# A change to a kernel

A Trainium2 kernel in raw Bass. Each change is traced through the code before it is run; then its result is given, and at the end why.

## The inputs

From the reference program:

~~~python
kernel_name = 'mk_metaformer_d2_conv_nchw384_2a48f6'
~~~

The reference program's inputs, by name, type and shape:

~~~text
x: float32 [8, 384, 32, 32]
L0_conv_in_proj_w: float32 [1536, 384]
L0_conv_conv_w: float32 [768, 3]
L0_conv_conv_b: float32 [768]
L0_conv_x_proj_w: float32 [56, 768]
L0_conv_dt_proj_w: float32 [768, 24]
L0_conv_dt_proj_b: float32 [768]
L0_conv_A_log: float32 [768, 16]
L0_conv_D: float32 [768]
L0_conv_out_proj_w: float32 [384, 768]
L0_ffn_W1: float32 [1536, 384]
L0_ffn_b1: float32 [1536]
L0_ffn_W2: float32 [384, 1536]
L0_ffn_b2: float32 [384]
L1_conv_offset: float32 [48, 2]
L1_ffn_W1: float32 [1536, 384]
L1_ffn_b1: float32 [1536]
L1_ffn_W2: float32 [384, 1536]
L1_ffn_b2: float32 [384]
~~~

## The kernel

This version passes the check below. Parts that the changes do not touch are left out, as marked.

~~~python
import concourse.bass as bass
from concourse import mybir
from contextlib import ExitStack
F32 = mybir.dt.float32
BF16 = mybir.dt.bfloat16
F32R = mybir.dt.float32r
ALU = mybir.AluOpType
ACT = mybir.ActivationFunctionType
AX = mybir.AxisListType
P = 128
B, DM, HW = 8, 384, 1024
CT = DM // P
DI = 2 * DM
KT = DI // P
NS = 16
DTR = (DM + 15) // 16
T = 512
NCHUNK = B * HW // T
STEPS = KT * NS
BC = 2 * NS
SLOTS = 12
BANKS = 4
BX, BY, BZ = 0, 1, 2
XROWS, XBC = 64, 32
GROUP = 4
POOL_N, POOL_LAG = (0, 1, 2, 4, 5, 7, 9, 10), 5
PE_N, TURN_N, SCALE_AHEAD, SCALED = (5, 7, 11, 13, 14, 15), (11, 13), 5, 2
SUM_AT = (4, 4, 8, 5, 10, 9, 10, 12, 11, 12, 15, 14, 13, 14, 15, 15)
COPY_Y, TURN_Y_AT, GATED_Y_AT = 5, (29, 38, 56, 73, 81, 1), (33, 42, 60, 76, 85, 2)
Y_IN = (BX, BZ, BY, BX, BX, BZ)
OUT_AT, OUT_PER = (0, 3, 11), (3, 3, 1)
OUT_IN, RES_AT = (BX, BY, BX), (13, 14, 22)
LAST_OUT_IN, EARLY_OUT_AT, LATE_OUT_AT = (BX, BY, BZ), (88, 82, 84), (89, 90, 91)
X_SUM_AT = 86
MEAN_AT, CENTER_AT, SQUARE_AT, VAR_AT, RSTD_AT, SCALE_AT = 18, 21, 25, 25, 31, 28
GATE_AT, GATE_IN = (20, 22, 37, 49, 62, 70), (BX, BZ, BY, BX, BY, BZ)
IN_AT, IN_IN = (28, 33, 34, 39, 45, 47), (BY, BZ, BX, BX, BY, BZ)
# ... lines 38 to 47 stand in the diff
TURN_B_AT, COPY_B_AT = 80, 90
DIAG_AT = (91, 94, 4, 9, 2, 7)
HALO_AT = 20
def later(c, first=0):
    return not isinstance(c, int) or c > first
def by_pool(c, q):
    k, n = q // NS, q % NS
    return len(POOL_N) * (KT * c + k) + len([m for m in POOL_N if m <= n])
def by_vector(c, q):
    k, n = q // NS, q % NS
    return (NS - len(POOL_N)) * (KT * c + k) + len([m for m in range(n + 1) if m not in POOL_N])
def by_drive(c, q):
    k, n = q // NS, q % NS
    return (NS - len(PE_N)) * (KT * c + k) + len([m for m in range(n + 1) if m not in PE_N])
def by_pe(c, q):
    k, n = q // NS, q % NS
    return len(PE_N) * (KT * c + k) + len([m for m in PE_N if m <= n])
def diag_n():
    return [n for n in PE_N if n not in TURN_N]
def diag_order():
    return sorted(range(len(diag_n())), key=lambda i: ((DIAG_AT[PE_N.index(diag_n()[i])] + NS) % STEPS, i))
def by_turn(c, q):
    k, n = q // NS, q % NS
    return len(TURN_N) * (KT * c + k) + TURN_N.index(n)
def by_sum(s, n):
    return s - n + sorted(range(NS), key=lambda m: (SUM_AT[m], m)).index(n) + 1
def out_at(m, k):
    return OUT_AT[m] + k // OUT_PER[m] + (m == 0 and k == KT - 1)
def b_row(n):
    return len([m for m in range(n) if m not in PE_N])
def b_rows(j):
    return [n for n in range(GROUP * j, GROUP * (j + 1)) if n not in PE_N]
class Lead:
    def __init__(self, nc, ctx):
        def sb(name, shape):
            return ctx.enter_context(nc.sbuf_tensor(f"{name}_lead", shape, F32))
        def sem(name):
            return ctx.enter_context(nc.semaphore(f"{name}_lead"))
        self.wsum, self.wmean = sb("wsum", [P, 2, GROUPS]), sb("wmean", [P, 2, GROUPS])
        self.one, self.eps = sb("one", [P, 1]), sb("eps", [P, 1])
# ... lines 88 to 92 left out
        at += CT * HW * 4
        self.w2 = nc.alloc_sbuf_tensor_at("w2", [P, MT, DM], F32R, offset=at)
        self.raw2 = nc.alloc_sbuf_tensor_at("raw2", [P, MT, DM], F32, offset=at)
        self.w1_in = [sem(f"w1_in{q}") for q in range(GROUPS)]
        self.x_first = [sem(f"x_first{h}") for h in range(HALVES)]
        self.w2_in, self.x_summed, self.x_stored = sem("w2_in"), sem("x_summed"), sem("x_stored")
        self.mean_full, self.centered, self.squared, self.var_full = (
            sem("mean_full"), sem("centered"), sem("squared"), sem("var_full"))
        self.ln_read, self.rstd_done, self.normed = sem("ln_read"), sem("rstd_done"), sem("normed")
        self.summed, self.sums_full, self.means_done, self.signed1 = (
            sem("summed"), sem("sums_full"), sem("means_done"), sem("signed1"))
def mixer(nc, x, x1, bc, in_wT, conv_w, conv_b, xp_wT, dt_wT, dt_b, A_log, D, out_wT, lead, W1T, W2T):
    with ExitStack() as ctx:
        def sb(name, shape, dt=F32):
            return ctx.enter_context(nc.sbuf_tensor(name, shape, dt))
        def bank(name):
            return ctx.enter_context(nc.psum_tensor(name, [P, T], F32))
        def sem(name):
            return ctx.enter_context(nc.semaphore(name))
        w_in = sb("w_in", [P, CT, 2 * DI])
        xn = sb("xn", [P, 2, CT, T])
        u = [sb("u0", [P, KT, T])]
        acc = sb("acc", [P, 3, T])
        xres = sb("xres", [P, CT, T])
        u.append(sb("u1", [P, KT, T]))
        w_out = sb("w_out", [P, KT, DM])
        w_x = sb("w_x", [P, KT, XROWS])
        w_dt = sb("w_dt", [DTR, DI])
        cw = sb("cw", [P, KT, 3])
        cb = sb("cb", [P, KT])
        dtb = sb("dtb", [P, KT])
        dskip = sb("dskip", [P, KT])
        aneg = sb("aneg", [P, KT, NS])
        ident = sb("ident", [P, P])
        mean_w = sb("mean_w", [P, 1])
        diag_d = sb("diag_d", [P, KT, P])
        eps_c = sb("eps_c", [P, 1])
        halo = sb("halo", [P, KT, 2])
        halo_mid = sb("halo_mid", [P, KT, 1])
# ... lines 132 to 138 stand in the diff
        b_t = sb("b_t", [P, 2, T // P, NS])
        diag_b = sb("diag_b", [P, len(diag_n()), T])
        dbu_t = sb("dbu_t", [P, SCALED, T])
        b_rep = sb("b_rep", [P, NS - len(PE_N), T])
        c_rep = sb("c_rep", [P, NS, T])
        slot = sb("slot", [P, SLOTS, T])
        carry = sb("carry", [P, STEPS])
        gate = sb("gate", [P, 2, T])
        yt = sb("yt", [P, T])
        state = ctx.enter_context(nc.psum_tensor("state", [P, BANKS, T], F32))
        ysum = bank("ysum")
        pg = [bank("px"), bank("py"), bank("pz")]
        px, py, pz = pg
# ... lines 152 to 158 stand in the diff
            sem("gap_set"), sem("consts"), sem("const_step"), sem("a_set"), sem("a_exp"), sem("diag_set"))
        halo_in, halo_step, halo_set = sem("halo_in"), sem("halo_step"), sem("halo_set")
        x_loaded = [sem("x_loaded0"), sem("x_loaded1")]
        xres_loaded, x_stored = sem("xres_loaded"), lead.x_stored
        mean_full, centered, squared, var_full = sem("mean_full"), sem("centered"), sem("squared"), sem("var_full")
        ln_done, rstd_done, normed = sem("ln_done"), sem("rstd_done"), sem("normed")
        in_full, in_read, conv_part, conv_done = sem("in_full"), sem("in_read"), sem("conv_part"), sem("conv_done")
        u_done = sem("u_done")
# ... lines 167 to 173 stand in the diff
        exp_done, scan_done, mult_done, pool_mult_done = sem("exp_done"), sem("scan_done"), sem("mult_done"), sem("pool_mult_done")
        red_done, carried = sem("red_done"), sem("carried")
        yt_copied, y_full, gated = sem("yt_copied"), sem("y_full"), sem("gated")
        z_full, z_read = sem("z_full"), sem("z_read")
        out_full, res_done = sem("out_full"), sem("res_done")
        block = ctx.enter_context(nc.Block())
        assert CT == 3
        XV = x.rearrange("b (t p) s -> b p t s", p=P)
        X1V = x1.rearrange("b (t p) s -> b p t s", p=P)
        @block.sync
        def _(sp):
            sp.dma_start(xn[:, 0], XV[0, :, :, 0:T]).then_inc(x_loaded[0], 16)
            sp.dma_start(w_in[:, :, 0:DI], in_wT.rearrange("(t p) n -> p t n", p=P)[:, :, 0:DI]).then_inc(in_w_in, 16)
            for o, i in ((cw, conv_w), (aneg, A_log)):
                sp.dma_start(o[:], i.rearrange("(t p) j -> p t j", p=P)).then_inc(params_in, 16)
            for o, i in ((cb, conv_b), (dtb, dt_b), (dskip, D)):
                sp.dma_start(o[:], i.rearrange("(t p) -> p t", p=P), allow_slow_non_contiguous=True).then_inc(params_in, 16)
            xw = xp_wT.rearrange("(t p) n -> p t n", p=P)
            sp.dma_start(w_x[:, :, XBC:], xw[:, :, DTR:]).then_inc(x_w_in, 16)
            sp.dma_start(w_x[:, :, 0:DTR], xw[:, :, 0:DTR]).then_inc(x_w_in, 16)
            sp.dma_start(w_dt[:], dt_wT).then_inc(dt_w_in, 16)
            sp.dma_start(xn[:, 1], XV[0, :, :, T:]).then_inc(x_loaded[1], 16)
            sp.dma_start(w_in[:, :, DI:], in_wT.rearrange("(t p) n -> p t n", p=P)[:, :, DI:]).then_inc(gate_w_in, 16)
            sp.dma_start(w_out[:], out_wT.rearrange("(t p) n -> p t n", p=P)).then_inc(out_w_in, 16)
            def load_x(image, c, h):
                sp.wait_ge(z_full, KT * (c + 1))
                sp.dma_start(xn[:, h], XV[image, :, :, h * T:(h + 1) * T]).then_inc(x_loaded[h], 16)
            def load_res(b, h):
                c = 2 * b + h
                if not isinstance(c, int) or c < NCHUNK - 1:
                    sp.wait_ge(var_full, c + 2)
                else:
                    sp.wait_ge(x_stored, 16 * c)
                nc.sync.sem_inc(res_free, 1)
                sp.dma_start(xres[:], XV[b, :, :, h * T:(h + 1) * T]).then_inc(xres_loaded, 16)
            def store(b, h):
                c = 2 * b + h
                sp.wait_ge(res_done, CT * (c + 1))
                sp.dma_start(X1V[b, :, :, h * T:(h + 1) * T], xres[:]).then_inc(x_stored, 16)
            def spread_b(d, h, j):
# ... lines 214 to 220 left out
                if later(d):
# ... lines 222 to 224 left out
            def spread_c(d, h, j):
                n = GROUP * j
                if later(d):
# ... lines 228 to 241 left out
            def chunk(b, h, before, after, more):
# ... lines 243 to 248 left out
                if after:
# ... lines 250 to 258 left out
            sp.wait_ge(z_full, KT * NCHUNK)
# ... lines 260 to 266 left out
            sp.wait_ge(out_full, CT * (NCHUNK - 1))
# ... lines 268 to 271 left out
        def _(pe):
            mm = nc.tensor.matmul
            mean = mean_w[:, 0:1].broadcast_to([P, P])
            def norm_mean(d, h, image):
                pe.wait_ge(x_loaded[h], 16 * (image + 1))
                if later(d, 1):
                    pe.wait_ge(res_done, CT * (d - 2) + 2)
                if isinstance(d, int) and d == 1:
                    pe.wait_ge(dt_read, 2)
# ... lines 281 to 288 left out
            def in_proj(d, h, m):
                if m == 0:
                    pe.wait_ge(normed, d + 1)
                if m == 1 and later(d):
                    pe.wait_ge(u_copied, KT * (d - 1) + 3)
                if m == 2 and later(d):
# ... lines 295 to 297 left out
                if m == 4:
                    if later(d):
# ... lines 300 to 302 left out
                if m == 5:
                    if later(d):
# ... lines 305 to 307 left out
                for t in range(CT):
                    last = mm(pg[IN_IN[m]][:], w_in[:, t, m * P:(m + 1) * P], xn[:, h, t], start=t == 0, stop=t == CT - 1)
# ... lines 310 to 316 left out
            def dt_proj(d, m):
                if m == 0:
                    pe.wait_ge(xp_read, d + 1)
                    if later(d):
                        pe.wait_ge(z_read, KT * (d - 1) + 4)
                if m == 1 and later(d):
                    pe.wait_ge(gated, KT * (d - 1) + 3)
                if m == 2 and later(d):
                    pe.wait_ge(u_copied, KT * (d - 1) + 5)
                if m == 3:
                    pe.wait_ge(dt_read, KT * d + 1)
                if m == 4:
                    if later(d):
# ... lines 330 to 334 left out
                mm(pg[DT_IN[m]][:], w_dt[:, m * P:(m + 1) * P], xp[0:DTR, :], start=True, stop=True).then_inc(dt_full, 1)
            def gate_proj(c, h, k):
                more = not isinstance(c, int) or c < NCHUNK - 1
                if k == 0:
                    if later(c):
                        pe.wait_ge(res_done, CT * c)
                    else:
                        pe.wait_ge(dt_read, EARLY)
                if k == 1:
                    pe.wait_ge(dt_read, KT * c + 6)
# ... lines 345 to 354 left out
                if k == 4:
                    if more:
                        pe.wait_ge(dt_read, KT * (c + 1) + 2)
                    else:
                        pe.wait_ge(gated, KT * c + 3)
                if k == 5:
                    if more:
                        pe.wait_ge(dt_read, KT * (c + 1) + 3)
                    else:
                        pe.wait_ge(u_copied, KT * c + 5)
                for t in range(CT):
                    last = mm(pg[GATE_IN[k]][:], w_in[:, t, DI + k * P:DI + (k + 1) * P], xn[:, h, t], start=t == 0, stop=t == CT - 1)
                last.then_inc(z_full, 1)
            def out_proj(c, h, m, ks, banks=OUT_IN):
                for k in ks:
# ... lines 370 to 380 left out
                    mm(pg[banks[m]][:], w_out[:, k, m * P:(m + 1) * P], u[h][:, k], start=k == 0, stop=False)
                    if k == KT - 1:
                        pe.wait_ge(xres_loaded, 16 * (c + 1))
                        mm(pg[banks[m]][:], ident[:], xres[:, m], start=False, stop=True).then_inc(out_full, 1)
            def sum_state(c, k, n):
                first, final = by_sum(n, n) == 1, by_sum(n, n) == NS
                if first and later(KT * c + k):
# ... lines 388 to 392 left out
                for j in range(T // P):
                    cols = slice(j * P, (j + 1) * P)
                    last = mm(ysum[:, cols], slot[:, (NS * k + n) % SLOTS, cols], ident[:], start=first and j == 0,
                              stop=final, is_transpose=True, skip_group_check=True)
                last.then_inc(red_done, 1)
            def bank_free(q):
                if q % NS in POOL_N:
                    pe.wait_ge(scan_done, STEPS * (NCHUNK - 1) + q + 1)
                else:
                    pe.wait_ge(mult_done, by_vector(NCHUNK - 1, q))
            def lead_mean(h):
                bank_free(STEPS - BANKS + h)
                pe.wait_ge(lead.x_summed, 2)
                mm(norm_bank[h], mean, xs[:, h], start=True, stop=True).then_inc(lead.mean_full, 1)
# ... lines 407 to 416 left out
            def turn_y(c, h, k):
                more = not isinstance(c, int) or c < NCHUNK - 1
                y = pg[Y_IN[k]] if more or k < KT - 1 else late_y
# ... lines 420 to 432 left out
                if k == 3:
                    if more:
                        pe.wait_ge(dt_read, KT * (c + 1) + 4)
# ... lines 436 to 451 left out
            def turn_u(c, k):
# ... lines 453 to 455 left out
                if k == 1:
                    pe.wait_ge(dt_read, KT * c + 5)
# ... lines 458 to 461 left out
                if k == 4:
                    if not isinstance(c, int) or c < NCHUNK - 1:
# ... lines 464 to 472 left out
            def turn_b(d):
                if later(d):
                    pe.wait_ge(u_copied, KT * d)
                else:
                    pe.wait_ge(dt_read, 3)
# ... lines 478 to 482 left out
            def drive(b, h, q):
# ... lines 484 to 493 left out
                elif later(STEPS * c + q, BANKS - 1):
# ... lines 495 to 506 left out
            def scan(b, h, before, after):
                c = 2 * b + h
                d = c + 1
                for q in range(STEPS):
                    if not after and q == STEPS - 1:
# ... lines 512 to 518 left out
                    if (q + BANKS) % NS in PE_N:
                        if q + BANKS < STEPS:
                            drive(b, h, q + BANKS)
                        elif after:
                            drive(b + h, 1 - h, q + BANKS - STEPS)
                    for k in range(KT):
                        if q == TURN_U_AT[k] and (after or k > 0):
                            turn_u(c if k > 0 else d, k)
                    if after and q == TURN_B_AT:
# ... lines 528 to 536 left out
                    for k in range(KT):
                        if q == DT_AT[k] and (after or k >= EARLY):
                            dt_proj(d if k < EARLY else c, k)
                        if q == GATE_AT[k]:
                            gate_proj(c, h, k)
                        if after and q == IN_AT[k]:
                            in_proj(d, 1 - h, k)
                    if after and q == MEAN_AT:
                        norm_mean(d, 1 - h, b + h)
                    if after and q == VAR_AT:
                        norm_var(d)
                    if after and q == XP_AT:
                        x_proj(d, 1 - h)
                    if not after:
# ... lines 551 to 567 left out
            for m in range(EARLY):
# ... lines 569 to 576 left out
            for i in range(0, NCHUNK // 2 - 1):
# ... lines 578 to 580 left out
            for n in sorted(range(NS), key=lambda m: (SUM_AT[m], m)):
                if SUM_AT[n] >= NS:
                    sum_state(NCHUNK - 1, KT - 1, n)
            lead_mean(1)
            turn_y(NCHUNK - 1, 1, KT - 1)
            lead_var(0)
            lead_var(1)
            out_proj(NCHUNK - 1, 1, 0, (KT - 1,), LAST_OUT_IN)
            out_proj(NCHUNK - 1, 1, 1, (KT - 1,), LAST_OUT_IN)
            lead_total()
            out_proj(NCHUNK - 1, 1, 2, (KT - 1,), LAST_OUT_IN)
        @block.scalar
        def _(act):
            af = nc.scalar.activation
            def norm_square(d, h):
                act.wait_ge(centered, d + 1)
                if later(d, 1):
                    act.wait_ge(x_stored, 16 * (d - 1))
                af(sq[:], xn[:, h], ACT.Square).then_inc(squared, 1)
            def norm_rstd(d):
                act.wait_ge(var_full, d + 1)
                af(py[:], py[:], ACT.Ln, bias=eps_c[:, 0:1]).then_inc(ln_done, 1)
                act.wait_ge(ln_done, d + 1)
                af(py[:], py[:], ACT.Exp, scale=-0.5).then_inc(rstd_done, 1)
            def conv_in(d, h, m, image):
                act.wait_ge(in_full, KT * d + m + 1)
                if later(KT * d + m, 2):
                    act.wait_ge(u_done, KT * d + m - 2)
                j = m % 3
                ps = pg[IN_IN[m]]
                if h == 0:
                    if m == 0 and later(d):
                        act.wait_ge(halo_set, image + 1)
                    af(halo[:, m], ps[:, T - 2:], ACT.Copy).then_inc(halo_in, 1)
                    af(acc[:, j], ps[:], ACT.Identity, bias=cb[:, m:m + 1], scale=cw[:, m, 2:3]).then_inc(in_read, 1)
                else:
                    if m == 0:
                        act.wait_ge(halo_set, image + 1)
                    for col in range(2):
                        af(acc[:, j, col:col + 1], ps[:, col:col + 1], ACT.Identity, bias=halo_bias[:, m, col:col + 1],
                           scale=cw[:, m, 2:3])
                    af(acc[:, j, 2:], ps[:, 2:], ACT.Identity, bias=cb[:, m:m + 1], scale=cw[:, m, 2:3]).then_inc(in_read, 1)
            def conv_silu(d, h, m):
                act.wait_ge(conv_done, KT * d + m + 1)
                if m == 0 and later(d, 1):
                    act.wait_ge(out_full, CT * (d - 1))
                af(u[h][:, m], acc[:, m % 3], ACT.Silu).then_inc(u_done, 1)
            def copy_xp(d):
                act.wait_ge(xp_full, d + 1)
                if later(d):
                    act.wait_ge(bc_stored, 16 * d)
                    act.wait_ge(dt_full, KT * d)
                    act.wait_ge(b_turned, d)
                af(xp[0:XROWS, :], pz[0:XROWS, :], ACT.Copy).then_inc(xp_read, 1)
            def store_bc(d, h):
                act.wait_ge(xp_read, d + 1)
# ... lines 637 to 653 stand in the diff
                    act.wait_ge(gated, KT * c + k - 1)
                af(gate[:, k % 2], pg[GATE_IN[k]][:], ACT.Silu).then_inc(z_read, 1)
            def decay(b, h, k, n):
                c = 2 * b + h
                q = NS * k + n
                s = STEPS * c + q
                if n == 0:
                    act.wait_ge(dt_done, KT * c + k + 1)
                if n in PE_N:
                    if later(s, SLOTS - 1):
                        act.wait_ge(red_done, by_sum(s - SLOTS, (n - SLOTS) % NS))
                    af(slot[:, q % SLOTS], dt[:, k], ACT.Exp, scale=aneg[:, k, n:n + 1]).then_inc(exp_done, 1)
                    return
                if (q < BANKS) == (h == 1):
                    act.wait_ge(carried, STEPS * (b + h) + q - BANKS + 1)
                elif later(s, BANKS - 1):
                    if (n - BANKS) % NS in POOL_N:
                        act.wait_ge(scan_done, s - BANKS + 1)
                    else:
                        act.wait_ge(mult_done, by_vector(c, q - BANKS) if q >= BANKS else by_vector(c - 1, q - BANKS + STEPS))
                af(state[:, (NS * k + n) % BANKS], dt[:, k], ACT.Exp, scale=aneg[:, k, n:n + 1]).then_inc(exp_done, 1)
            def keep_state(b, q):
                if q % NS in POOL_N:
                    act.wait_ge(scan_done, STEPS * 2 * b + q + 1)
                    last = slot[:, q % SLOTS, T - 1:T]
                else:
                    act.wait_ge(mult_done, by_vector(2 * b, q))
                    last = state[:, q % BANKS, T - 1:T]
                af(carry[:, q:q + 1], last, ACT.Copy).then_inc(carried, 1)
            def residual(c, m, banks=OUT_IN):
                act.wait_ge(out_full, CT * c + m + 1)
                af(xres[:, m], pg[banks[m]][:], ACT.Copy).then_inc(res_done, 1)
            def copy_u(c, k):
                act.wait_ge(u_turned, KT * c + k + 1)
                if later(KT * c + k):
                    act.wait_ge(scaled, len(TURN_N) * (KT * c + k))
                    act.wait_ge(pe_dbu_done, by_pe(c, NS * (k - 1) + diag_n()[-1]))
                af(dtu_t[:], pz[:], ACT.Copy).then_inc(u_copied, 1)
            def copy_b(d, h):
                act.wait_ge(b_turned, d + 1)
                if later(d, 1):
# ... lines 695 to 698 left out
            def set_diag(d, h, i):
                n = diag_n()[i]
                act.wait_ge(b_copied, d + 1)
                if later(d):
                    act.wait_ge(pe_dbu_done, by_pe(d - 1, STEPS - NS + n))
                for j in range(T // P):
                    last = af(diag_b[:, i, j * P:(j + 1) * P], ident[:], ACT.Copy, scale=b_t[:, h, j, n:n + 1])
                last.then_inc(diag_b_set, 1)
            def scale_u(c, h, q):
# ... lines 708 to 714 left out
                elif later(c):
                    act.wait_ge(pe_dbu_done, by_pe(c - 1, turns[at - SCALED]))
                for j in range(T // P):
                    cols = slice(j * P, (j + 1) * P)
                    last = af(dbu_t[:, at % SCALED, cols], dtu_t[:, cols], ACT.Copy, scale=b_t[:, h, j, n:n + 1])
                last.then_inc(scaled, 1)
            def lead_square(h):
                act.wait_ge(lead.centered, h + 1)
                act.wait_ge(mult_done, by_vector(NCHUNK - 1, STEPS - 1))
                act.wait_ge(pool_mult_done, by_pool(NCHUNK - 1, STEPS - 1))
                af(c_rep[:, CT * h:CT * (h + 1)], lead.xn[:, :, h * T:(h + 1) * T], ACT.Square).then_inc(lead.squared, 1)
            def lead_rstd(h):
                act.wait_ge(lead.var_full, h + 1)
                af(ln[:, h], norm_bank[h], ACT.Ln, bias=lead.eps[:, 0:1]).then_inc(lead.ln_read, 1)
                act.wait_ge(lead.ln_read, h + 1)
                af(norm_bank[h], ln[:, h], ACT.Exp, scale=-0.5).then_inc(lead.rstd_done, 1)
            def lead_sign(q):
                cols = slice(q * (HID // GROUPS), (q + 1) * (HID // GROUPS))
                act.wait_ge(lead.means_done, GROUPS)
                af(lead.w1[:, :, cols], lead.raw1[:, :, cols], ACT.Sign, bias=lead.wmean[:, 0, q:q + 1]).then_inc(lead.signed1, 1)
            def copy_y(c, k):
                act.wait_ge(red_done, STEPS * c + NS * (k + 1))
                if later(KT * c + k):
                    act.wait_ge(y_full, KT * c + k)
                af(yt[:], ysum[:], ACT.Copy).then_inc(yt_copied, 1)
            def scan(b, h, before, after):
                c = 2 * b + h
                d = c + 1
                for q in range(STEPS):
                    if h == 0 and q >= BANKS:
                        keep_state(b, q - BANKS)
                    if h == 1 and q < BANKS:
                        keep_state(b, STEPS - BANKS + q)
                    decay(b, h, q // NS, q % NS)
                    if q % NS == COPY_Y:
                        if q >= NS:
                            copy_y(c, q // NS - 1)
                        elif before:
                            copy_y(c - 1, KT - 1)
                    for m in range(CT):
                        if before and q == RES_AT[m]:
                            residual(c - 1, m)
                    for k in range(KT):
                        if q == COPY_U_AT[k] and (after or k > 0):
                            copy_u(c if k > 0 else d, k)
                    if (q + SCALE_AHEAD) % NS in TURN_N:
                        scale_u(c, h, q + SCALE_AHEAD)
                    if after and q == COPY_B_AT:
                        copy_b(d, 1 - h)
                    for i in range(len(diag_n())):
                        if q == DIAG_AT[PE_N.index(diag_n()[i])]:
                            if q < NS:
                                if before:
                                    set_diag(c, h, i)
                            elif after:
                                set_diag(d, 1 - h, i)
                    if after and q == SQUARE_AT:
                        norm_square(d, 1 - h)
                    if after and q == RSTD_AT:
                        norm_rstd(d)
# ... lines 775 to 781 stand in the diff
                    for g in range(len(SILU_AT)):
                        if q == SILU_AT[g]:
                            if after:
                                for m in SILU_CONV[g]:
# ... lines 786 to 791 stand in the diff
                        store_bc(d, 1 - h)
            act.wait_ge(consts, 1)
            norm_square(0, 0)
            nc.scalar.preload_act_table_set("natural_log_exp_and_others")
            norm_rstd(0)
            act.wait_ge(params_in, 16 * 5)
            af(aneg[:], aneg[:], ACT.Exp).then_inc(a_exp, 1)
            act.wait_ge(a_set, 1)
            for g in range(0, KT, 3):
                for m in range(g, g + 3):
# ... lines 802 to 813 stand in the diff
            copy_u(0, 0)
            scan(0, 0, False, True)
            for i in range(0, NCHUNK // 2 - 1):
                scan(i, 1, True, True)
                scan(i + 1, 0, True, True)
            scan(B - 1, 1, True, False)
            copy_y(NCHUNK - 1, KT - 1)
            lead_square(0)
            lead_square(1)
            lead_rstd(0)
            lead_rstd(1)
            for m in range(CT):
                residual(NCHUNK - 1, m, LAST_OUT_IN)
            lead_sign(0)
        @block.gpsimd
        def _(pool):
            tt = nc.gpsimd.tensor_tensor
            nc.gpsimd.memset(ident[:], 0.0).then_inc(const_step, 1)
            nc.gpsimd.memset(eps_c[:], 1e-6)
            nc.gpsimd.memset(mean_w[:], 1.0 / DM)
            nc.gpsimd.memset(lead.one[:], 1.0)
            nc.gpsimd.memset(lead.eps[:], 1e-5)
            pool.wait_ge(const_step, 1)
            nc.gpsimd.affine_select(out=ident[:], in_=ident[:], compare_op=ALU.not_equal, fill=1.0, base=0,
# ... lines 838 to 846 stand in the diff
                if later(KT * c + k, 1):
                    pool.wait_ge(u_turned, KT * c + k - 1)
                    pool.wait_ge(dbu_done, (NS - len(PE_N)) * (KT * c + k - 1))
                tt(dtu[:, k % 2], dt[:, k], u[h][:, k], ALU.mult).then_inc(dtu_done, 1)
            def drive(c, k, n):
                q = NS * k + n
                s = STEPS * c + q
                if n == 0:
                    pool.wait_ge(dtu_done, KT * c + k + 1)
                if k == 0 and n == b_rows(n // GROUP)[0]:
                    pool.wait_ge(b_in[n // GROUP], 16 * (c + 1))
                if later(s, SLOTS - 1):
                    pool.wait_ge(red_done, by_sum(s - SLOTS, (n - SLOTS) % NS))
                tt(slot[:, q % SLOTS], dtu[:, k % 2], b_rep[:, b_row(n)], ALU.mult).then_inc(dbu_done, 1)
            def pool_times_c(b, h, q):
                c = 2 * b + h
                n = q % NS
                pool.wait_ge(scan_done, STEPS * c + q + 1)
                if q < NS:
                    pool.wait_ge(c_in[n // GROUP], 16 * (c + 1))
                if h == 0:
                    pool.wait_ge(carried, STEPS * b + q + 1)
                tt(slot[:, q % SLOTS], slot[:, q % SLOTS], c_rep[:, n], ALU.mult).then_inc(pool_mult_done, 1)
# ... lines 870 to 876 stand in the diff
                tt(xs, xs, lead.xn[:, 2].rearrange(by_half, h=2), ALU.add).then_inc(lead.x_summed, 1)
            def halo_terms(image):
                pool.wait_ge(halo_in, KT * (image + 1))
                tt(halo_bias[:], cw[:, :, 0:1].broadcast_to([P, KT, 2]), halo[:], ALU.mult)
                tt(halo_mid[:], cw[:, :, 1:2], halo[:, :, 1:2], ALU.mult).then_inc(halo_step, 1)
                pool.wait_ge(halo_step, 2 * image + 1)
                tt(halo_bias[:, :, 0:1], halo_bias[:, :, 0:1], halo_mid[:], ALU.add).then_inc(halo_step, 1)
                pool.wait_ge(halo_step, 2 * image + 2)
                tt(halo_bias[:], halo_bias[:], cb[:].unsqueeze(2).broadcast_to([P, KT, 2]), ALU.add).then_inc(halo_set, 1)
            def scan(b, h, before, after):
                c = 2 * b + h
                for q in range(STEPS):
                    if q % NS not in PE_N:
                        drive(c, q // NS, q % NS)
                    if q >= POOL_LAG and (q - POOL_LAG) % NS in POOL_N:
                        pool_times_c(b, h, q - POOL_LAG)
                    if before and q < POOL_LAG and (q - POOL_LAG) % NS in POOL_N:
# ... lines 894 to 902 stand in the diff
                        if q // NS + 1 < KT:
# ... lines 904 to 911 stand in the diff
                scan(i, 1, True, True)
                scan(i + 1, 0, True, True)
            scan(B - 1, 1, True, False)
            for q in range(STEPS - POOL_LAG, STEPS):
                if q % NS in POOL_N:
                    pool_times_c(B - 1, 1, q)
        @block.vector
        def _(dve):
            v = nc.vector
            def norm_center(d, h, image):
                dve.wait_ge(mean_full, d + 1)
                dve.wait_ge(x_loaded[h], 16 * (image + 1))
                v.tensor_tensor(xn[:, h], xn[:, h], py[:].unsqueeze(1).broadcast_to([P, CT, T]), ALU.subtract).then_inc(centered, 1)
            def norm_scale(d, h):
                dve.wait_ge(rstd_done, d + 1)
                v.tensor_tensor(xn[:, h], xn[:, h], py[:].unsqueeze(1).broadcast_to([P, CT, T]), ALU.mult).then_inc(normed, 1)
            def conv(d, m):
                a, ps = acc[:, m % 3], pg[IN_IN[m]]
                dve.wait_ge(in_read, KT * d + m + 1)
                v.scalar_tensor_tensor(a[:, 1:], ps[:, 0:T - 1], cw[:, m, 1:2], a[:, 1:], ALU.mult, ALU.add).then_inc(conv_part, 1)
                dve.wait_ge(conv_part, KT * d + m + 1)
                v.scalar_tensor_tensor(a[:, 2:], ps[:, 0:T - 2], cw[:, m, 0:1], a[:, 2:], ALU.mult, ALU.add).then_inc(conv_done, 1)
            def recur(b, h, k, n):
                c = 2 * b + h
                q = NS * k + n
                s = STEPS * c + q
                dve.wait_ge(exp_done, s + 1)
                if n in PE_N:
                    dve.wait_ge(pe_dbu_done, by_pe(c, q))
                else:
                    dve.wait_ge(dbu_done, by_drive(c, q))
                if h == 1 and q == 0:
                    dve.wait_ge(carried, STEPS * (b + 1) - BANKS)
                if h == 1 and q == STEPS - BANKS:
                    dve.wait_ge(carried, STEPS * (b + 1))
                to = slot[:, q % SLOTS] if n in POOL_N else state[:, q % BANKS]
                decay, drive = state[:, q % BANKS], slot[:, q % SLOTS]
                if n in PE_N:
                    decay, drive = drive, decay
                v.tensor_tensor_scan(to, decay, drive, carry[:, q:q + 1] if h else 0.0,
                                     ALU.mult, ALU.add).then_inc(scan_done, 1)
# ... lines 953 to 958 left out
            def gated_y(c, h, k):
                dve.wait_ge(y_full, KT * c + k + 1)
                dve.wait_ge(z_read, KT * c + k + 1)
                y = late_y if isinstance(c, int) and KT * c + k == KT * NCHUNK - 1 else pg[Y_IN[k]][:]
# ... lines 963 to 972 left out
            def lead_sum(q):
                dve.wait_ge(lead.w1_in[q], 16)
                cols = slice(q * (HID // GROUPS), (q + 1) * (HID // GROUPS))
                v.tensor_reduce(lead.wsum[:, 0, q:q + 1], lead.raw1[:, :, cols], AX.XY, ALU.add).then_inc(lead.summed, 1)
# ... lines 977 to 980 left out
            def scan(b, h, before, after):
# ... lines 982 to 984 left out
                for q in range(STEPS):
# ... lines 986 to 989 left out
                    if after and q == CENTER_AT:
                        norm_center(d, 1 - h, b + h)
                    if after and q == SCALE_AT:
                        norm_scale(d, 1 - h)
                    for k in range(KT):
                        if after and q == CONV_AT[k]:
# ... lines 996 to 1013 left out
            for i in range(0, NCHUNK // 2 - 1):
# ... lines 1015 to 1019 left out
            gated_y(NCHUNK - 1, 1, KT - 1)
# ... lines 1021 to 1028 left out
FFN_B = GROUPS * (B // GROUPS)
# ... lines 1030 to 1040 left out
SIDE = 32
# ... lines 1042 to 1044 left out
NMAT = 2 * CT * PPG
# ... lines 1046 to 1054 left out
def layers(nc, x, out, tops, lead, offset, W1T, b1, W2T, b2):
    assert B // GROUPS == 1 and CT == 3 and MT == 12 and AHEAD == 4
    with ExitStack() as ctx:
# ... lines 1058 to 1068 left out
        def sb(name, shape, dt=F32):
            return ctx.enter_context(nc.sbuf_tensor(f"{name}_l", shape, dt))
        def sem(name):
            return ctx.enter_context(nc.semaphore(f"{name}_l"))
# ... lines 1073 to 1102 left out
        lag, whole, part, scale = sb("lag", [P, SIDE]), sb("whole", [P, NMAT]), sb("part", [P, NMAT]), sb("scale", [P, NMAT])
# ... lines 1104 to 1151 left out
        def _(sp):
# ... lines 1153 to 1175 left out
            def load_d(d):
# ... lines 1177 to 1186 left out
                if d < B and MOVED[d] == B - 1:
                    sp.wait_ge(lead.x_stored, 16 * NCHUNK)
# ... lines 1189 to 1415 left out
        def _(act):
# ... lines 1417 to 1425 left out
            def norm_rstd(f):
                n = ln_index(f)
                nc.scalar.preload_act_table_set("natural_log_exp_and_others")
                for h in range(HALVES):
# ... lines 1430 to 1434 left out
                    af(rstd[:, half(h)], ph[h][:], ACT.Ln, bias=eps_t[:, 0:1]).then_inc(ln_read, 1)
                for h in range(HALVES):
                    act.wait_ge(ln_read, HALVES * n + h + 1)
                    r = rstd[:, half(h)]
                    af(r, r, ACT.Exp, scale=-0.5).then_inc(rstd_done, 1)
# ... lines 1440 to 1449 left out
            def up_bias(f, m, h):
# ... lines 1451 to 1454 left out
                af(hid[:, m, half(h)], ph[h][:], ACT.Identity, bias=bias1[:, f // FFN_B, m:m + 1]).then_inc(up_read, 1)
# ... lines 1456 to 1458 left out
            def gelu(f, k):
# ... lines 1460 to 1467 left out
                af(g[:, k % 2], hid[:, k], ACT.Gelu, scale=gain[0][:]).then_inc(gelu_done, 1)
            def down_bias(f, m):
                if m == 0:
                    act.wait_ge(down_full, MT * (f + 1))
                    if f == 0:
                        act.wait_ge(lead.x_stored, 16 * NCHUNK)
# ... lines 1474 to 1477 left out
                for h in range(HALVES):
                    af(y2[:, m, half(h)], acc[HALVES * m + h][:], ACT.Identity,
                       bias=bias2[:, f // FFN_B, m:m + 1]).then_inc(down_read, 1)
            def image(f, before, more, more2):
# ... lines 1482 to 1522 left out
                else:
# ... lines 1524 to 1526 left out
                    for k in range(3, MT):
# ... lines 1528 to 1531 left out
                        if f == LAST[0] and k == 9:
                            nc.scalar.preload_act_table_set("natural_log_exp_and_others")
                            act.wait_ge(tapped, 2)
                            af(blocks[:], blocks[:], ACT.Exp, scale=-2.0).then_inc(gauss, 1)
# ... lines 1536 to 1538 left out
            def sign1(layer, q):
                act.wait_ge(means_done, q + 1 if layer == 0 else GROUPS + 3)
                af(w1[:, :, group(HID, q)], raw1[:, :, group(HID, q)], ACT.Sign, bias=wmean[:, 0, q:q + 1]).then_inc(signed1, 1)
            def sign2(layer, q):
                act.wait_ge(means_done, GROUPS + 1 if layer == 0 else GROUPS + 3)
                af(w2[:, :, group(DM, q)], raw2[:, :, group(DM, q)], ACT.Sign, bias=wmean[:, 1, q:q + 1]).then_inc(signed2, 1)
# ... lines 1545 to 1560 left out
            def rstd_of_d(d):
                for h in range(HALVES):
# ... lines 1563 to 1567 left out
                    af(rstd[:, half(h)], ph[h][:], ACT.Ln, bias=(eps_c if d < B else eps_t)[:, 0:1]).then_inc(ln_read_d, 1)
                for h in range(HALVES):
                    act.wait_ge(ln_read_d, HALVES * d + h + 1)
                    af(ph[h][:], rstd[:, half(h)], ACT.Exp, scale=-0.5).then_inc(rstd_d, 1)
# ... lines 1572 to 1591 left out
            for m in range(MT):
# ... lines 1593 to 1603 left out
                if m == VAR_BEFORE:
                    norm_rstd(1)
                    act.wait_ge(tapped, 1)
                    af(tap[:], tap[:], ACT.Exp, scale=-2.0).then_inc(gauss, 1)
# ... lines 1608 to 1610 left out
            nc.scalar.preload_act_table_set("natural_log_exp_and_others")
# ... lines 1612 to 1638 left out
        def _(dve):
# ... lines 1640 to 1677 left out
            def top_across(f, j, count):
# ... lines 1679 to 1681 left out
                v.tensor_scalar(gain[j][:], ph[1][:, 0:1], Q_EPS, 1.0 / Q_BOUND, ALU.add, ALU.mult).then_inc(top_eps[j], 1)
# ... lines 1683 to 1690 left out
            def result_gain(f):
# ... lines 1692 to 1694 left out
                v.tensor_scalar(gain[1][:], gain[1][:], Q_EPS, 1.0 / Q_BOUND, ALU.add, ALU.mult).then_inc(top_eps[1], 1)
# ... lines 1696 to 1699 left out
            def add_residual(f, m):
                dve.wait_ge(quant, CT * f + m + 1)
                dve.wait_ge(xres_loaded, 16 * (f + 1))
                v.scalar_tensor_tensor(y2[:, m], y2[:, m], -Q_CLIP, xres[:, m], ALU.max, ALU.add).then_inc(added, 1)
# ... lines 1704 to 1773 left out
            def group_sum1(layer, q):
                dve.wait_ge(w1_in[q], 16 * (layer + 1))
                return v.tensor_reduce(wsum[:, 0, q:q + 1], raw1[:, :, group(HID, q)], AX.XY, ALU.add)
            def group_sum2(layer, q):
                dve.wait_ge(w2_in, 16 * (layer + 1))
                return v.tensor_reduce(wsum[:, 1, q:q + 1], raw2[:, :, group(DM, q)], AX.XY, ALU.add)
# ... lines 1780 to 1783 left out
            def taps():
# ... lines 1785 to 1792 left out
                then(v.tensor_scalar(whole[:], off[:], MAGIC, None, ALU.add))
                then(v.tensor_scalar(whole[:], whole[:], MAGIC, None, ALU.subtract))
                then(v.tensor_tensor(part[:], off[:], whole[:], ALU.subtract))
                for j in range(5):
                    then(v.tensor_scalar(tap[:, j], part[:], float(j - 2), None, ALU.add))
                v.tensor_tensor(tap[:], tap[:], tap[:], ALU.mult).then_inc(tapped, 1)
            def taps_sum():
                then(v.tensor_scalar(tmp[:, 0], whole[:], lag[:, 0:1], None, ALU.add))
# ... lines 1801 to 1803 left out
                then(v.tensor_tensor(tmp[:, 3], tap[:, 0], tap[:, 1], ALU.add))
                for j in range(2, 5):
                    then(v.tensor_tensor(tmp[:, 3], tmp[:, 3], tap[:, j], ALU.add))
                then(v.reciprocal(tmp[:, 3], tmp[:, 3]))
                then(v.tensor_tensor(scale[:], tmp[:, 2], tmp[:, 3], ALU.mult))
                assert chain[0] == SETUP_STEPS
            def blocks_part():
                dve.wait_ge(up_full, UPS)
                then(v.tensor_tensor(work[:], over_j(lag[:]), over_o(whole[:]), ALU.add))
                then(v.tensor_tensor(blocks[:], work[:], over_o(part[:]), ALU.add))
                v.tensor_tensor(blocks[:], blocks[:], blocks[:], ALU.mult).then_inc(tapped, 1)
                then(v.tensor_tensor(work[:], work[:], work[:], ALU.mult))
            def blocks_rest():
# ... lines 1817 to 1820 left out
                then(v.tensor_tensor(blocks[:], blocks[:], over_o(scale[:]), ALU.mult))
# ... lines 1822 to 1921 left out
        def _(pool):
            tt = nc.gpsimd.tensor_tensor
# ... lines 1924 to 1937 left out
            def sum_tiles(f):
# ... lines 1939 to 1945 left out
                tt(o[:], xn[:, 0], xn[:, 1], ALU.add).then_inc(x_summed, 1)
                pool.wait_ge(x_summed, 2 * n - 1)
                tt(o[:], o[:], xn[:, 2], ALU.add).then_inc(x_summed, 1)
            def sum_tiles_d(d):
# ... lines 1950 to 1957 left out
                tt(o[:], a[:, 0], a[:, 1], ALU.add).then_inc(x_summed_d, 1)
                pool.wait_ge(x_summed_d, 2 * d + 1)
                tt(o[:], o[:], a[:, 2], ALU.add).then_inc(x_summed_d, 1)
            def sum_squares(f):
                pool.wait_ge(squared, HALVES * (ln_index(f) + 1))
                tt(sq[:, :, 0], sq[:, :, 0], sq[:, :, 1], ALU.add).then_inc(sq_summed, 1)
                pool.wait_ge(sq_summed, 2 * sq_index(f) - 1)
                tt(sq[:, :, 0], sq[:, :, 0], sq[:, :, 2], ALU.add).then_inc(sq_summed, 1)
            def add_moved(d):
# ... lines 1967 to 1971 left out
                for t in range(CT):
                    pool.wait_ge(te_done, CT * d + t + 1)
                    tt(res[:, t].rearrange("p (y x) -> p y x", x=SIDE), te[:, t].rearrange("p (x y) -> p y x", y=SIDE),
                       xres[:, t].rearrange("p (y x) -> p y x", x=SIDE), ALU.add).then_inc(added_d, 1)
# ... lines 1976 to 2025 left out
~~~

## The check

Each version is built for the chip and then run in the instruction-level simulator with its race detector on. The run must end, and the outputs must be finite and agree with the reference within bounds. A version can fail by a data race, a semaphore race, a deadlock, NaN or inf, wrong values, a read of memory that it has not written, or a refusal by the build. The simulator fills memory that was never written with NaN and refuses most reads of bytes that still belong to an earlier tile.

## Change 1, to the kernel above

~~~diff
--- before.py
+++ after.py
@@ -38,10 +38,10 @@
 CONV_IN_AT, CONV_AT = (33, 38, 41, 46, 50, 54), (31, 37, 40, 45, 50, 51)
 SILU_AT = (31, 45, 57, 80)
 SILU_CONV, SILU_GATE = ((), (0, 1, 2), (3, 4, 5), ()), ((0, 1), (2,), (3,), (4, 5))
+SOFT = ((4, 6), (), (), (0, 4))
 XP_AT, XP_COPY_AT = 53, 60
 DT_AT, DT_IN = (57, 59, 63, 65, 2, 18), (BX, BY, BZ, BX, BZ, BZ)
 DT_READ_AT = (63, 65, 73, 77, 9, 23)
-DT_ADD_AT = (67, 72, 77, 92, 30, 38)
 EARLY = 4
 DT_U_AT = 4
 TURN_U_AT, COPY_U_AT = (84, 13, 29, 44, 60, 75), (95, 20, 36, 48, 68, 84)
@@ -132,7 +132,6 @@
         halo_bias = sb("halo_bias", [P, KT, 2])
         sq = xres
         xp = sb("xp", [P, T])
-        rl = sb("rl", [P, EARLY, T])
         dt = sb("dt", [P, KT, T])
         dtu = sb("dtu", [P, 2, T])
         dtu_t = sb("dtu_t", [P, T])
@@ -152,7 +151,7 @@
         late_y = state[:, (STEPS - 2) % BANKS]
         norm_bank = [state[:, (STEPS - BANKS + h) % BANKS] for h in range(2)]
         total_bank = state[:, (STEPS - 1) % BANKS]
-        xs, ln = rl[:, 0:2], rl[:, 2:4]
+        xs, ln = u[0][:, 0:2], u[0][:, 2:4]
         in_w_in, params_in, x_w_in, dt_w_in = sem("in_w_in"), sem("params_in"), sem("x_w_in"), sem("dt_w_in")
         out_w_in, gate_w_in = sem("out_w_in"), sem("gate_w_in")
         gap_set, consts, const_step, a_set, a_exp, diag_set = (
@@ -167,7 +166,7 @@
         xp_full, xp_read, bc_stored = sem("xp_full"), sem("xp_read"), sem("bc_stored")
         b_in, c_in = ([sem(f"{name}{j}") for j in range(NS // GROUP)] for name in ("b_in", "c_in"))
         bc_seen, res_free, c_free = sem("bc_seen"), sem("res_free"), sem("c_free")
-        dt_full, dt_read, sp_exp, sp_done, dt_done = sem("dt_full"), sem("dt_read"), sem("sp_exp"), sem("sp_done"), sem("dt_done")
+        dt_full, dt_read, dt_done = sem("dt_full"), sem("dt_read"), sem("dt_done")
         dtu_done, dbu_done, pe_dbu_done = sem("dtu_done"), sem("dbu_done"), sem("pe_dbu_done")
         u_turned, u_copied, b_turned, b_copied, diag_b_set, scaled = (
             sem("u_turned"), sem("u_copied"), sem("b_turned"), sem("b_copied"), sem("diag_b_set"), sem("scaled"))
@@ -637,17 +636,10 @@
                 act.dma_start(bc[h], xp[XBC:XROWS, :]).then_inc(bc_stored, 16)
             def dt_read_tile(d, m):
                 act.wait_ge(dt_full, KT * d + m + 1)
-                if m < 2 and later(d):
-                    act.wait_ge(dt_done, KT * d + m - 1)
-                if m >= EARLY:
-                    act.wait_ge(dt_done, KT * d + m - EARLY + 1)
-                af(dt[:, m], pg[DT_IN[m]][:], ACT.Abs, bias=dtb[:, m:m + 1])
-                af(rl[:, m % EARLY], pg[DT_IN[m]][:], ACT.Relu, bias=dtb[:, m:m + 1]).then_inc(dt_read, 1)
-            def softplus(d, m):
-                act.wait_ge(dt_read, KT * d + m + 1)
-                af(dt[:, m], dt[:, m], ACT.Exp, scale=-1.0).then_inc(sp_exp, 1)
-                act.wait_ge(sp_exp, KT * d + m + 1)
-                af(dt[:, m], dt[:, m], ACT.Ln, bias=1.0).then_inc(sp_done, 1)
+                af(dt[:, m], pg[DT_IN[m]][:], ACT.Identity, bias=dtb[:, m:m + 1]).then_inc(dt_read, 1)
+            def softplus(d, first, end):
+                act.wait_ge(dt_read, KT * d + end)
+                af(dt[:, first:end], dt[:, first:end], ACT.Softplus).then_inc(dt_done, end - first)
             def gate_silu(c, k):
                 act.wait_ge(z_full, KT * c + k + 1)
                 if later(KT * c + k, 1):
@@ -775,7 +767,6 @@
                     for k in range(KT):
                         if q == DT_READ_AT[k] and (after or k >= EARLY):
                             dt_read_tile(d if k < EARLY else c, k)
-                            softplus(d if k < EARLY else c, k)
                     for k in range(KT):
                         if after and q == CONV_IN_AT[k]:
                             conv_in(d, 1 - h, k, b)
@@ -786,6 +777,8 @@
                                     conv_silu(d, 1 - h, m)
                             for k in SILU_GATE[g]:
                                 gate_silu(c, k)
+                            if SOFT[g] and (after or SOFT[g][0] >= EARLY):
+                                softplus(d if SOFT[g][0] < EARLY else c, *SOFT[g])
                             nc.scalar.preload_act_table_set("natural_log_exp_and_others")
                     if after and q == XP_COPY_AT:
                         copy_xp(d)
@@ -802,12 +795,12 @@
                     conv_in(0, 0, m, 0)
                 for m in range(g, g + 3):
                     conv_silu(0, 0, m)
-            nc.scalar.preload_act_table_set("natural_log_exp_and_others")
             copy_xp(0)
             store_bc(0, 0)
             for m in range(EARLY):
                 dt_read_tile(0, m)
-                softplus(0, m)
+            softplus(0, 0, EARLY)
+            nc.scalar.preload_act_table_set("natural_log_exp_and_others")
             copy_b(0, 0)
             for i in diag_order():
                 set_diag(0, 0, i)
@@ -838,9 +831,6 @@
                                     pattern=[[-1, P]], channel_multiplier=1).then_inc(const_step, 1)
             pool.wait_ge(const_step, 2)
             nc.gpsimd.sem_inc(consts, 1)
-            def dt_add(d, m):
-                pool.wait_ge(sp_done, KT * d + m + 1)
-                tt(dt[:, m], dt[:, m], rl[:, m % EARLY], ALU.add).then_inc(dt_done, 1)
             def dt_u(c, h, k):
                 pool.wait_ge(dt_done, KT * c + k + 1)
                 pool.wait_ge(u_done, KT * (c + 1))
@@ -870,7 +860,7 @@
             def sum_x():
                 pool.wait_ge(lead.x_first[0], 16)
                 pool.wait_ge(lead.x_first[1], 16)
-                pool.wait_ge(dt_done, KT * NCHUNK)
+                pool.wait_ge(out_full, CT * (NCHUNK - 1))
                 by_half = "p (h s) -> p h s"
                 tt(xs, lead.xn[:, 0].rearrange(by_half, h=2), lead.xn[:, 1].rearrange(by_half, h=2), ALU.add).then_inc(lead.x_summed, 1)
                 pool.wait_ge(lead.x_summed, 1)
@@ -894,9 +884,6 @@
                         pool_times_c(b if h else b - 1, 1 - h, q - POOL_LAG + STEPS)
                     if h == 0 and q == HALO_AT:
                         halo_terms(b)
-                    for k in range(KT):
-                        if q == DT_ADD_AT[k] and (after or k >= EARLY):
-                            dt_add(c + 1 if k < EARLY else c, k)
                     if not after and q == X_SUM_AT:
                         sum_x()
                     if q % NS == DT_U_AT:
@@ -904,8 +891,6 @@
                             dt_u(c, h, q // NS + 1)
                         elif after:
                             dt_u(c + 1, 1 - h, 0)
-            for m in range(EARLY):
-                dt_add(0, m)
             dt_u(0, 0, 0)
             scan(0, 0, False, True)
             for i in range(0, NCHUNK // 2 - 1):
~~~

### Trace

1. The hunks, in the diff's order.
   - Constants: `SOFT` is added and `DT_ADD_AT` goes.
   - SBUF: `rl` [P, 4, T] goes, which is 8192 bytes per partition.
   - `xs, ln` move from `rl` to `u[0][:, 0:2]` and `u[0][:, 2:4]`.
   - Semaphores `sp_exp` and `sp_done` go; `dt_done` stays.
   - `dt_read_tile` loses two `dt_done` waits and becomes one Identity into `dt`. `softplus` becomes one ACT.Softplus over `dt[:, first:end]`, adding `end - first` to `dt_done`.
   - The ScalarE scan loses its per-tile softplus and gains one per Silu group. The prologue does one softplus and then the table preload.
   - GpSimd: `dt_add` goes, with its loops.
   - `sum_x` waits on `out_full` instead of `dt_done`.

2. Counts of `dt_read` and `dt_done`. In the prologue tiles 0..3 raise `dt_read` to 4, `softplus(0, 0, 4)` waits for 4, and `dt_done` becomes 4. In chunk 0, tiles 4 and 5 are read at q=9 and q=23; group 0 at q=31 runs `softplus(0, 4, 6)`, which waits for 6 and makes `dt_done` 6. Tiles 0..3 of chunk 1 are read at q=63, 65, 73, 77; group 3 at q=80 waits for `dt_read` 10 and makes `dt_done` 10. In chunk 15 `after` is false, so only (4, 6) runs: wait 96, `dt_done` 96 = 6·16. All producers are ScalarE in program order, so each wait has one meaning.

3. Does a consumer wait on something produced later by itself? `decay` at q=64 needs `dt_done` 6c+5, given at q=31. `dt_u(c + 1, 1 - h, 0)` on GpSimd at q=84 needs 6(c+1)+1, given at ScalarE q=80. ScalarE at q=80 depends on scans near q=76, whose drives GpSimd has already issued. No cycle appears.

4. Do the removed waits expose `dt` to an overwrite while GpSimd still reads it? Tile 0 of chunk d is written at q=63 of chunk c. Before that, `decay` has waited for a scan or multiply near q=58, and `recur` for a GpSimd-driven n waits `dbu_done`, and `drive` with n == 0 waits `dtu_done` for that k. Hence `dt_u(c, h, 0)` through k=3 has finished. Tiles 1, 2, 3 at 65, 73, 77 have the same chain, and tiles 4 and 5 at q=9 and q=23 follow scans of the next chunk. ScalarE's own earlier reads are covered by the same chain: `recur` waits `exp_done` for those decays before the scan or multiply that ScalarE waits for. This closes. The in-place Softplus is held by `act.wait_ge(dt_read, KT * d + end)`.

5. Is the operand legal? `dt[:, first:end]` is a contiguous fp32 SBUF view, at most 4·512 = 2048 elements, under the ScalarE limit of 64K. An increment of 4 or 2 on a compute instruction and the presence of Softplus in a table set are not settled: the Trainium skill does not list Softplus among its examples, and its quick rule speaks of compute increments of 1. Neither is evidence of a failure.

6. Is `u[0]` free of its mixer users at `sum_x`? The new wait is `out_full` 3·15 = 45. The last chunk has h=1 and uses `u[1]`. Chunk 14's output matmuls are the last readers of `u[0]`, and their third tile's final matmul raises `out_full` to 45. Chunk 15 raises it only at k=KT-1, which comes after `lead_mean`. So `mixer`'s own accesses under the name `u0` are ordered.

7. Who else owns those bytes? `Lead` places tensors by address: `nc.alloc_sbuf_tensor_at("w2", [P, MT, DM], F32R, offset=at)` and `raw2` at the same offset, after `at += CT * HW * 4`, a step the size of `lead.xn`. Line 88 to 92 hide the starting offset, so the sizes are compared.
   - Lead: `raw1` of CT·HID, with HID = 12·128 = 1536, is 18432 bytes. `lead.xn` is 3·1024·4 = 12288. `raw2` is 12·384·4 = 18432. Total 49152.
   - Mixer, in allocation order: `w_in` 3·1536·4 = 18432, `xn` 2·3·512·4 = 12288, `u0` 6·512·4 = 12288, `acc` 3·512·4 = 6144. Total 49152.

   The two runs match at each border: `raw1` covers `w_in`, `lead.xn` covers `xn`, and `raw2` covers exactly `u0` plus `acc`. `xres` and `u1` come afterwards, which explains why `u1` is allocated apart from `u0`.

8. Does the loading order agree with that overlay? SyncE has `sp.wait_ge(z_full, KT * NCHUNK)` followed by hidden lines: 96 gate projections end the use of `w_in` and `xn`. Next comes `sp.wait_ge(out_full, CT * (NCHUNK - 1))`, followed by hidden lines: 45 ends the use of `u0`. That is the release needed by a load into `raw2` with `lead.w2_in`; `group_sum2` for layer 0 waits `w2_in` 16. The hidden DMA text itself cannot be quoted, but no other printed resource freed by `out_full` 45 fits this queue position as well.

9. What follows at the tail? Under step 7, `xs` is the first 4096 bytes of `raw2`, and `ln` the next 4096. After `out_full` reaches 45, SyncE may issue the `raw2` DMA while `sum_x` waits on the very same value and writes `xs` on GpSimd at q=86. `sum_x` waits only for `x_first`, `out_full` and its own `x_summed`; none names `w2_in`. The PE reads `xs` in `lead_mean`, and ScalarE writes `ln` in `lead_rstd`, with no wait on the DMA either. The Trainium skill's DMA page says only a completion semaphore shows that a transfer's data has landed. Nothing orders the two writers. Formerly `rl` lay beyond the 49152 bytes, which is why no such wait was needed.

10. Forecast. The counters, the `dt` overwrites and the waits around Softplus close. The overlay of `u0` by `raw2` leaves GpSimd and ScalarE writes beside an unordered DMA write on any schedule, ahead of the corrupted weights that would follow. The remaining doubt is the hidden base offset and Softplus support. A data race is forecast.

Verdict before the run: it fails with a data race (chance of passing: 10 in 100).

### Result

The version failed with a data race.

~~~text
RaceCondition: Single-core race (core 0)
WRITE(u0) without proper synchronization with prior op WRITE(raw2_53) that updates w2_in_lead to 16, but this WRITE only waited on w2_in_lead >= 0. The prior op is SDMA packets on HWDGE queue of SP (qSPDynamicHW) engines 0,1,2,3,4,5,6,7,8,9,10,11,12,13,14,15 (#193 on engine 0).
Prior Instruction I-586 :  SP DMACopy wait:S[out_full]>=45 out=[dt.float32@raw2_53_set:[[4608, 128], [384, 12], [1, 380]]] in=[dt.float32@in_W2T_0_set:[[384, 128], [49152, 12], [1, 380]]] queue=qSPDynamicHW mode=Copy oob_is_err=True cce_op=AluOpType.bypass single_packet=False ant_dge_precooked=True  update:S[w2_in_lead]+=16
Current Instruction I-28310 :  PL TensorTensor wait:S[out_full]>=45 out=[dt.float32@u0_set:[[3072, 128], [1, 1024]]] in=[dt.float32@xn_l_51_set:[[3072, 128], [1, 1024]], dt.float32@xn_l_51_set+1024:[[3072, 128], [1, 1024]]] op=AluOpType.add  update:S[x_summed_lead]++1
~~~

## Trying a fix

Step 9 found this: I-586 is SyncE's `raw2` load, raising `w2_in_lead` to 16, and I-28310 is the first `sum_x` write to `u0`; both wait only for `out_full` 45. `xs` and `ln` need bytes outside the overlay. `dt` tiles 0..3 are finished by then.

~~~diff
--- before.py
+++ after.py
@@ -152,5 +152,5 @@
         norm_bank = [state[:, (STEPS - BANKS + h) % BANKS] for h in range(2)]
         total_bank = state[:, (STEPS - 1) % BANKS]
-        xs, ln = u[0][:, 0:2], u[0][:, 2:4]
+        xs, ln = dt[:, 0:2], dt[:, 2:4]
         in_w_in, params_in, x_w_in, dt_w_in = sem("in_w_in"), sem("params_in"), sem("x_w_in"), sem("dt_w_in")
         out_w_in, gate_w_in = sem("out_w_in"), sem("gate_w_in")
~~~

`dt` is allocated beyond the 49152 overlaid bytes. Before `sum_x` at q=86, GpSimd has waited for scan 81, which follows all decays below q=64; its own `dt_u` reads precede. `ln` is written after `lead_square` waited for the last Pool multiply. Chunk 15 does not refill tiles 0..3. No space is added. An unprinted reader of `dt`, or a later fault hidden by the abort, remains possible. Chance of passing: 86 in 100.

The patched version passed the check.

The pass confirms that `dt` tiles 0..3 can hold `xs` and `ln`. It cures the fault in the simulator (not run on a chip) and gives up nothing of the change. "both wait only for `out_full` 45" is too narrow: `sum_x` first waits for 16 on both `x_first` semaphores. Its `out_full` wait stays, though no printed access of `sum_x` needs it now. That `dt` lies beyond the overlay rested on the left-out base offset.

## Why change 1 failed

A semaphore value that ends the old use of a buffer releases every new writer that waits for it, and orders none of them against another. Before the change `xs` lay in `rl`, a tensor of its own. The Trainium skill's DMA page gives the other half: only the full completion count shows that data has landed. A chip would be harmed: either the sums or the second weight matrix could be overwritten (not run).

The trace in hindsight. One clause of step 1 is false: the ScalarE scan does not gain a softplus per Silu group, since `SOFT` is empty for groups 1 and 2 and only groups 0 and 3 gain one. Step 2 counts this correctly and the forecast does not rest on it. Step 9 decided the case. Steps 7 and 8 rested on left-out lines: the base offset, the width behind 18432 bytes for `raw1`, and the DMA text. The message settles the load and the overlap of `raw2` with `u0`; it does not show the exact borders. The step 5 doubts over Softplus and increments of 4 and 2 are settled for build and simulator only, since the patched version keeps both and passed. The corrupted weights of step 10 are a consequence, not a second fault, and the move to `dt` removes them.

To carry over. When scratch is moved into a buffer that looks dead, check which address-placed tensor reuses those bytes and whether anything orders its load against the new accesses. A release that both wait for does not, and neither do two separate releases without a further wait between them.
